# A change to a kernel

A Trainium2 kernel in raw Bass. Each change is traced through the code before it is run; then its result is given, and at the end why.

## The inputs

From the reference program:

~~~python
kernel_name = 'mk_gnn_preln_d2_gnn_r8_5fbe4b'
~~~

The reference program's inputs, by name, type and shape:

~~~text
x: float32 [1250, 512]
src: int32 [40000]
dst: int32 [40000]
edge_attr_512: float32 [40000, 512]
L0_gnn_Wm: float32 [512, 512]
L0_gnn_bm: float32 [512]
L0_gnn_Wu: float32 [512, 1024]
L0_gnn_bu: float32 [512]
L0_gnn_gamma: float32 [512]
L0_gnn_beta: float32 [512]
L1_gnn_W1: float32 [512, 1024]
L1_gnn_b1: float32 [1024]
L1_gnn_W2: float32 [1024, 512]
L1_gnn_b2: float32 [512]
L1_gnn_eps: float32 [1]
~~~

## The kernel

This version passes the check below. Parts that the changes do not touch are left out, as marked.

~~~python
from contextlib import ExitStack
import concourse.bass as bass
from concourse import mybir
F32 = mybir.dt.float32
F32R = mybir.dt.float32r
BF16 = mybir.dt.bfloat16
I32 = mybir.dt.int32
U16 = mybir.dt.uint16
ALU = mybir.AluOpType
ACT = mybir.ActivationFunctionType
AX = mybir.AxisListType
P = 128
# ... lines 13 to 16 left out
TURNS = 2
W = 22
# ... lines 19 to 25 stand in the diff
def gnn_kernel(nc, x, src, dst, edge, Wm, bm, Wu, bu, gamma, beta, W1, b1, W2, b2, eps, out):
    N, D = x.shape
    E = edge.shape[0]
    HID = W1.shape[1]
    NT = -(-N // P)
    NP = NT * P
    TAIL = N - (NT - 1) * P
    FC = D // P
    KC = HID // P
    GE = SUB * P
    NG = -(-E // GE)
    ETAIL = E - (NG - 1) * GE
    GP = NG + 1
    HB = NT
    KW = HB * W
    AW = NP + W
# ... lines 42 to 71 stand in the diff
    CONV_AT = FULL + 1
    PIECE_AT = FULL + 2
# ... lines 74 to 79 left out
    assert IN_LOOP <= 2 * NT and HAS_AT[-1] < NG and DEG_AT < OUT_AT and len(FOLD_AT) == HB - 1
    assert len(BIAS_AT) == NT and all(BIAS_AT[b] <= HAS_AT[b] for b in range(NT))
# ... lines 82 to 84 left out
    def place(name, shape, dt, offset=None):
        size = mybir.dt.size(dt)
        for n in shape[1:]:
            size *= n
        if offset is None:
            offset = at[0]
            at[0] += -(-size // 32) * 32
        return nc.alloc_sbuf_tensor_at(name, shape, dt, offset=offset), offset
# ... lines 93 to 106 stand in the diff
    bmB, _ = place("bmB", [P, FC, QUAD], F32, hh_at + 18432)
    onesP, _ = place("onesP", [P, P], F32, hh_at + 18944)
    acc, _ = place("acc", [P, NP], U16, w1_at)
    Dsum, _ = place("Dsum", [P, NP], F32, w1_at + NP * 2)
    TB = 3
    xt = [place(f"xt{i}", [P, D], F32, w1_at + i * 2048)[0] for i in range(TB)]
    PAIRS = -(-NG // 2)
    stream_at = at[0]
    ea = [place(f"ea{s}", [P, SUB, D], F32)[0] for s in range(SLOTS)]
    oneD = [place(f"oneD{s}", [P, SUB, W], F32)[0] for s in range(SUM_HOTS)]
    packed_sums = [place(f"packed_sums{s}", [P, D // 2], F32)[0] for s in range(TURNS)]
    turned_sums = [place(f"turned_sums{s}", [P, D // 2], F32)[0] for s in range(TURNS)]
    oneK = [place("oneK0", [P, 2, 2, KW, 2], BF16)[0]]
    at[0] = -(-at[0] // 64) * 64
    ARc, arc_at = place("ARc", [P, NT, 512], F32R)
    ARd, _ = place("ARd", [P, NT, 256], F32R, arc_at + NT * 256 * 4)
    AR, _ = place("AR", [P, NT, NP], F32R, stream_at)
    hid, _ = place("hid", [P, KC, NP], F32, stream_at)
# ... lines 125 to 128 left out
    dst_i, _ = place("dst_i", [P, GE], I32, arc_at + 8 * GE * 4)
    src_i, _ = place("src_i", [P, GE], I32, arc_at + 9 * GE * 4)
# ... lines 131 to 135 left out
    genE, _ = place("genE", [P, SUB, D], F32, arc_at)
# ... lines 137 to 140 left out
    rest, _ = place("rest", [P, D], F32, idx_at)
# ... lines 142 to 144 left out
    parts, _ = place("parts", [P, 2, D], F32, gen_at)
    genD, _ = place("genD", [P, SUB, P], F32, gen_at)
    genS, _ = place("genS", [P, SUB, P], BF16, gen_at + SUB * P * 4)
    genK, _ = place("genK", [P, SUB, P], BF16, gen_at + SUB * P * 6)
    idxT["hit"], _ = place("T_hit", [P, SUB, GP], F32, gen_at + SUB * P * 8)
    assert SUB * P * 8 + SUB * GP * 4 <= TB * 2048
    iotaF, _ = place("iotaF", [P, P], F32)
    iotaP, _ = place("iotaP", [P, 256, 2], BF16)
    ident, _ = place("ident", [P, P], F32)
    gammaB, _ = place("gammaB", [P, D], F32)
    buB, bu_at = place("buB", [P, D], F32)
    betaB, _ = place("betaB", [P, D], F32, bu_at)
    cbB, cb_at = place("cbB", [P, D], F32)
    b2B, _ = place("b2B", [P, D], F32, cb_at)
    pid, _ = place("pid", [P, 1], F32)
    onesF, _ = place("onesF", [P, 1], F32)
    mhalf, _ = place("mhalf", [P, NT], F32)
    bmC, _ = place("bmC", [P, FC], F32)
    b1C, _ = place("b1C", [P, KC], F32)
    epsC, epsC_at = place("epsC", [P, 1], F32)
    eps1, _ = place("eps1", [P, 1], F32)
    warm, _ = place("warm", [P, 1], F32, epsC_at)
    m4, _ = place("m4", [P, 4], F32)
    offs, _ = place("offs", [P, 4], U16)
    offrow, _ = place("offrow", [1, NG * 4], U16)
    most, _ = place("most", [P, 1], F32)
    most1_f, _ = place("most1_f", [1, 1], F32)
    most1, _ = place("most1", [1, 1], I32)
    nunc_f, _ = place("nunc_f", [1, 2], F32)
    nunc, _ = place("nunc", [1, 2], I32)
    stats, _ = place("stats", [P, NT, 6], F32)
    mv, _ = place("mv", [P, NT, 2], F32)
    mv2, _ = place("mv2", [P, NT, 2], F32)
    ve, _ = place("ve", [P, NT], F32)
    ve2, _ = place("ve2", [P, NT], F32)
    rs, _ = place("rs", [P, NT], F32)
    rs2, _ = place("rs2", [P, NT], F32)
    rs0, _ = place("rs0", [P, NT], F32)
    nb0, _ = place("nb0", [P, NT], F32)
    nb, _ = place("nb", [P, NT], F32)
    degs, _ = place("degs", [P, NT], F32)
    rdeg, _ = place("rdeg", [P, NT], F32)
    has, _ = place("has", [P, NT], F32)
    assert at[0] <= nc.sbuf_usable_end, at[0] - nc.sbuf_usable_end
    ctx = ExitStack()
    with ctx:
        ps = ctx.enter_context(nc.psum_tensor("ps", [P, 8, 512], F32))
        def sem(name):
            return ctx.enter_context(nc.semaphore(name))
        add_step = sem("add_step")
        agg_done = sem("agg_done")
        banks_zero = sem("banks_zero")
# ... lines 197 to 202 stand in the diff
        c_mm = sem("c_mm")
        cb_done = sem("cb_done")
        centered = sem("centered")
        consts = sem("consts")
# ... lines 207 to 210 left out
        ct_done = sem("ct_done")
# ... lines 212 to 249 left out
        ln0 = sem("ln0")
# ... lines 251 to 257 left out
        offs_in = sem("offs_in")
# ... lines 259 to 262 left out
        prep = sem("prep")
# ... lines 264 to 274 left out
        sums_zero = sem("sums_zero")
# ... lines 276 to 288 left out
        wu1_in = sem("wu1_in")
        wu2_in = [sem(f"wu2_in{half}") for half in range(2)]
        wuT_done = sem("wuT_done")
# ... lines 292 to 295 left out
        x_in = sem("x_in")
# ... lines 297 to 303 left out
        edge_tail = edge[(NG - 1) * GE:E, :].rearrange("(p j) d -> p j d", j=2)
        TP = ETAIL // 2
        GEN = NG * (1 + HB)
        @block.sync
        def _(sp):
            sp.wait_ge(pads_set, 2)
# ... lines 310 to 316 stand in the diff
                    sp.wait_ge(sums_done, n - SLOTS + 1)
                if n < NG - 1:
                    sp.dma_start(ea[n % SLOTS][:].rearrange("p (h j) d -> p h j d", h=2), edge_g[n]).then_inc(ea_in[n % SLOTS], 16)
                else:
                    sp.dma_start(ea[n % SLOTS][0:TP, 0:2, :], edge_tail).then_inc(ea_in[n % SLOTS], 16)
                if n == 1:
# ... lines 323 to 328 stand in the diff
                if n == SMALL_AT:
                    sp.dma_start(b1C[:], b1.rearrange("(k p) -> p k", p=P), allow_slow_non_contiguous=True).then_inc(small_in, 16)
                if n == SMALL_AT + 4:
                    sp.dma_start(epsC[:], eps.rearrange("(a d) -> a d", a=1).broadcast_to([P, 1])).then_inc(small_in, 16)
                if n == SMALL_AT + 8:
                    sp.dma_start(gammaB[:], gamma.rearrange("(a d) -> a d", a=1).broadcast_to([P, D])).then_inc(late_in, 16)
                if n == GEN_AT + 2:
                    sp.wait_ge(prep, PREP_ALL)
                    uncovered = sp.value_load(nunc[0:1, 0:1], min_val=0, max_val=2 * E)
# ... lines 338 to 348 left out
            sp.dma_start(betaB[:], beta.rearrange("(a d) -> a d", a=1).broadcast_to([P, D])).then_inc(late_in, 16)
            sp.wait_ge(deg_step, 3 + NT)
            sp.dma_start(b2B[:], b2.rearrange("(a d) -> a d", a=1).broadcast_to([P, D])).then_inc(late_in, 16)
# ... lines 352 to 365 left out
            for b in range(NT):
                rows = P if b < NT - 1 else TAIL
                sp.wait_ge(y_done, b + 1)
                sp.dma_start(out[b * P:b * P + rows, :], U[0:rows, b, :]).then_inc(stored, 16)
            sp.wait_ge(stored, 16 * NT)
        @block.gpsimd
        def _(pool):
            nc.gpsimd.memset(dst_i[:], NP - 1).then_inc(pads_set, 1)
            nc.gpsimd.memset(src_i[:], 0).then_inc(pads_set, 1)
            nc.gpsimd.iota(iotaF[:], [[1, P]], base=0, channel_multiplier=0, allow_small_or_imprecise_dtypes=True).then_inc(consts, 1)
            nc.gpsimd.iota(pid[:], [[1, 1]], base=0, channel_multiplier=1, allow_small_or_imprecise_dtypes=True).then_inc(consts, 1)
            nc.gpsimd.memset(mhalf[:], -0.5).then_inc(consts, 1)
            nc.gpsimd.memset(onesF[:], 1.0).then_inc(consts, 1)
            nc.gpsimd.memset(offs[:], 0).then_inc(consts, 1)
            nc.gpsimd.memset(X[:, NT - 1, :], 0.0).then_inc(pads_set, 1)
            nc.gpsimd.iota(iotaP[:], [[1, 256], [0, 2]], base=0, channel_multiplier=0, allow_small_or_imprecise_dtypes=True).then_inc(consts, 1)
# ... lines 382 to 386 left out
            pool.wait_ge(consts, 3)
            pool.wait_ge(ve_ready, 1)
            nc.gpsimd.tensor_tensor(rs0[:], ve[:], mhalf[:], ALU.pow).then_inc(rs_ready, 1)
            def add_sums_of(n):
# ... lines 391 to 393 left out
                for half, first in enumerate((loaded[0] & 0xFFFF, loaded[0] >> 16)):
                    first = nc.s_assert_within(first, 0, NP - 1, skip_runtime_bounds_check_because="each is the least of indices of nodes")
                    cols = aggT[:, :, bass.ds(first, W)]
                    if half == 0:
                        pool.wait_ge(turned_out, n + 1)
                    if n > 0 or half > 0:
                        pool.wait_ge(early_step, n * 2 + half)
                    sums = turned_sums[n % TURNS][:].rearrange("p (f q) -> p f q", f=FC)[:, :, half * QUAD:half * QUAD + W]
                    nc.gpsimd.tensor_tensor(cols, sums, cols, ALU.add).then_inc(early_step, 1)
            pool.wait_ge(offs_in, 16)
            pool.wait_ge(sums_zero, 1)
# ... lines 405 to 416 left out
            with pool.Fori(0, NT) as b:
                t = U[:, bass.ds(b, 1), :]
                nc.gpsimd.tensor_tensor(t, t, b2B[:].rearrange("p (a d) -> p a d", a=1), ALU.add).then_inc(res_step, 1)
                pool.wait_ge(res_step, b * 3 + 1)
                nc.gpsimd.tensor_tensor(t, t, Hh[:, bass.ds(b, 1), :].bitcast(F32), ALU.add).then_inc(res_step, 1)
                pool.wait_ge(res_step, b * 3 + 2)
                nc.gpsimd.tensor_tensor(t, t, Hl[:, bass.ds(b, 1), :].bitcast(F32), ALU.add).then_inc(res_step, 1)
        @block.scalar
# ... lines 425 to 435 stand in the diff
            def zero_counts(first, last):
                words = A16[:, first:last, :].bitcast(F32)
                nc.scalar.activation(words, iotaF[:, 0:1].rearrange("p (a b) -> p a b", a=1).broadcast_to(list(words.shape)), ACT.Copy,
# ... lines 439 to 449 stand in the diff
                    act.wait_ge(turned, n - TURNS + 1)
                nc.scalar.copy(packed_sums[n % TURNS][:], ps[:, n % 2, 0:D // 2]).then_inc(packed_out, 1)
            def turned_copy(n):
# ... lines 453 to 455 left out
                nc.scalar.copy(turned_sums[n % TURNS][:], ps[:, 2 + n % 2, 0:D // 2]).then_inc(turned_out, 1)
            def h0(b):
                if b == 0:
                    act.wait_ge(nb_ready, 1)
                nc.scalar.activation(X[:, b, :], X[:, b, :], ACT.Relu, bias=nb0[:, b:b + 1], scale=rs0[:, b:b + 1]).then_inc(h0_ready, 1)
            def transposed_h0(b):
                act.wait_ge(hT_mm, b + 1)
                nc.scalar.copy(U[:, b, :], ps[:, ASIDE_BANK["transpose", b], :]).then_inc(hT_done, 1)
            def u1_out(b):
                act.wait_ge(u1_mm, b + 1)
                nc.scalar.copy(U[:, b, :], ps[:, ASIDE_BANK["u1", b], :]).then_inc(u1_done, 1)
# ... lines 467 to 472 stand in the diff
                act.wait_ge(h0_ready, b + 1)
                nc.scalar.copy(Hh[:, b, :], X[:, b, :]).then_inc(hi0_ready, 1)
            def piece_conv(i):
# ... lines 476 to 481 left out
                    act.wait_ge(piece_mm, 2 * NT)
# ... lines 483 to 489 stand in the diff
                for b in range(NT):
                    if U_AT[b][FC - 1] == n - 1:
                        u1_out(b)
                if n < EARLY:
# ... lines 494 to 507 stand in the diff
                        h0(b)
# ... lines 509 to 513 left out
            nc.scalar.activation(eps1[:], epsC[:], ACT.Copy, bias=1.0).then_inc(eps_ready, 1)
# ... lines 515 to 519 left out
            large = act.value_load(most1[0:1, 0:1], min_val=0, max_val=E + P)
# ... lines 521 to 527 left out
            def full_conv(c):
                nc.scalar.copy(AR[:, c, :], A16[:, c, 0:NP]).then_inc(conv, 1)
            def h0_again(b):
# ... lines 531 to 533 left out
                nc.scalar.activation(h0t[b % TB][:], xt[b % TB][:], ACT.Relu, bias=nb0[:, b:b + 1], scale=rs0[:, b:b + 1]).then_inc(h0t_ready, 1)
# ... lines 535 to 537 left out
            def h1(b):
                act.wait_ge(nb2_ready, b + 1)
                act.wait_ge(piece_mm, 2 * NT + b + 1)
                nc.scalar.activation(X[:, b, :], U[:, b, :], ACT.Relu, bias=nb[:, b:b + 1], scale=rs2[:, b:b + 1]).then_inc(h1_ready, 1)
            def h1_high(b):
                act.wait_ge(h1_ready, b + 1)
                nc.scalar.copy(Hh[:, b, :], X[:, b, :]).then_inc(hi1_ready, 1)
            def h1T(b):
                act.wait_ge(h1T_mm, b + 1)
                act.wait_ge(c_mm, b + 1)
                nc.scalar.activation(aggT[:, :, b * P:(b + 1) * P], ps[:, 6 + b % 2, :].rearrange("p (f n) -> p f n", f=FC),
                                     ACT.Copy, scale=eps1[:, 0:1]).then_inc(h1T_done, 1)
# ... lines 550 to 562 left out
            def hidden(start, cols, n):
                for k in range(KC):
                    act.wait_ge(hid_mm, n * KC + k + 1)
                    nc.scalar.activation(hid[:, k, bass.ds(start, cols)], ps[:, CHUNK_BANK[k % 4], 0:cols], ACT.Relu,
                                         bias=b1C[:, k:k + 1]).then_inc(hid_done, 1)
            with act.Fori(0, NQ - 1) as q:
                hidden(q * 512, 512, q)
            hidden(QS[-1][0], N - QS[-1][0], NQ - 1)
        @block.vector
        def _(dve):
            V = nc.vector
            count = [0]
            def step(ins):
                count[0] += 1
                ins.then_inc(prep, 1)
                dve.wait_ge(prep, count[0])
            V.memset(ps[:, 0:2, 0:256], 0.0).then_inc(banks_zero, 1)
            dve.wait_ge(consts, 2)
            V.tensor_scalar(ident[:], iotaF[:], pid[:, 0:1], None, ALU.is_equal).then_inc(ident_ready, 1)
            dve.wait_ge(idx_in, 64)
            G = slice(0, NG)
            def halves(t):
# ... lines 585 to 601 stand in the diff
            step(V.tensor_reduce(m4[G, 2:3], big[G, :], AX.X, ALU.add))
            step(V.tensor_copy(offs[G, 2:3], m4[G, 2:3]))
            assert count[0] == PREP_OFFS
# ... lines 605 to 612 left out
            def sums_hots(n):
                if n >= SUM_HOTS:
                    dve.wait_ge(sums_done, n - SUM_HOTS + 1)
                n1 = idxT["srel"][:, :, n:n + 1].broadcast_to([P, SUB, W])
                V.tensor_tensor(oneD[n % SUM_HOTS][:], iotaF[:, 0:W].rearrange("p (a n) -> p a n", a=1).broadcast_to([P, SUB, W]), n1,
# ... lines 618 to 636 left out
            def add_counts(m, half, first):
                cols = A16[:, :, bass.ds(first, W)]
                if half == 0:
                    dve.wait_ge(counts_done, m + 1)
                if m > 0 or half > 0:
                    dve.wait_ge(add_step, m * 2 + half)
                V.tensor_tensor(cols, ps[:, 4 + m % 2, half * KW:(half + 1) * KW].rearrange("p (h w) -> p h w", w=W), cols, ALU.add).then_inc(add_step, 1)
            def turn_blocks(n):
# ... lines 645 to 649 left out
                V.transpose(turned_sums[n % TURNS][:], ps[:, n % 2, 0:D // 2]).then_inc(blocks_turned, 1)
            def add_sums_of(n, half, first):
                cols = aggT[:, :, bass.ds(first, W)]
# ... lines 653 to 660 left out
            def bias_out():
                dve.wait_ge(ct_mm, FC + 1)
                V.tensor_copy(cbB[:], ps[:, ASIDE_BANK["product", FC], :]).then_inc(cb_done, 1)
            def add_bias(b):
# ... lines 665 to 667 left out
                V.tensor_tensor(U[:, b, :], U[:, b, :], buB[:], ALU.add).then_inc(bu_added, 1)
            def low_h0(b):
                dve.wait_ge(hi0_ready, b + 1)
                dve.wait_ge(hT_mm, b + 1)
                V.tensor_tensor(Hl[:, b, :], X[:, b, :], Hh[:, b, :].bitcast(F32), ALU.subtract).then_inc(low0_ready, 1)
            def fold(c):
                if c > 1:
                    dve.wait_ge(fold_step, c - 1)
                here = A16[:, c, 0:NP]
# ... lines 677 to 680 left out
                V.tensor_tensor(Dsum[:] if c == HB - 1 else acc[:], before, here, ALU.add).then_inc(fold_step, 1)
            def degrees():
                dve.wait_ge(deg_mm, 1)
                V.tensor_reduce(most1_f[0:1, 0:1], ps[0:1, DEG_BANK, 256:256 + P], AX.X, ALU.max).then_inc(most_ready, 1)
# ... lines 685 to 690 left out
            def has_bias(b):
# ... lines 692 to 695 left out
                V.scalar_tensor_tensor(U[:, b, :], cbB[:], has[:, b:b + 1], U[:, b, :], ALU.mult, ALU.add).then_inc(deg_step, 1)
            def piece_out(q, f):
                start, cols = QS[q]
                part = aggT[:, f, start:start + cols]
                V.tensor_tensor(part, ps[:, 4 + f, 0:cols], part, ALU.add).then_inc(agg_done, 1)
# ... lines 701 to 703 left out
            dve.wait_ge(consts, 6)
# ... lines 705 to 709 left out
                key_hots(p)
                source_hots(p)
# ... lines 712 to 727 stand in the diff
                if n > EARLY:
                    turn_blocks(n - 1)
# ... lines 730 to 732 left out
                for m in COUNTS[n]:
# ... lines 734 to 738 left out
                    elif ahead < PAIRS:
# ... lines 740 to 743 left out
                if n == OUT_AT:
# ... lines 745 to 748 left out
                    dve.wait_ge(agg_done, FC)
                if n > EARLY:
                    for half in range(2):
                        add_sums_of(n - 1, half, sum_first[half])
                if n < len(MOMENTS):
# ... lines 754 to 762 stand in the diff
                    bias_out()
                for b in range(NT):
                    if HH_AT[b] == n:
                        low_h0(b)
                for c in range(1, HB):
                    if FOLD_AT[c - 1] == n:
                        fold(c)
                if n == FOLD_AT[-1] + 1:
                    dve.wait_ge(fold_step, HB - 1)
                    V.tensor_reduce(most[:], Dsum[:], AX.X, ALU.max).then_inc(fold_step, 1)
# ... lines 773 to 780 left out
                if n == GEN_AT:
                    dve.wait_ge(add_step, COUNTED[n] * 2)
                    uncovered = dve.value_load(nunc[0:1, 0:1], min_val=0, max_val=2 * E)
                    with dve.If(uncovered > 0):
                        dve.wait_ge(early_step, n * 2)
                        V.tensor_scalar(valid[G, :], dst_f[G, :], 1.0, None, ALU.add).then_inc(gen_prep, 1)
                        V.memset(idxT["hit"][:], 0.0).then_inc(gen_out, 1)
                        dve.wait_ge(gen_prep, 1)
                        V.tensor_tensor(big[G, :], valid[G, :], big[G, :], ALU.mult).then_inc(gen_prep, 1)
                        dve.wait_ge(gen_prep, 2)
                        V.tensor_scalar(big[G, :], big[G, :], 1.0, None, ALU.subtract).then_inc(gen_prep, 1)
# ... lines 792 to 798 left out
                        with dve.Fori(0, NT) as b:
                            with dve.Fori(0, NG) as g:
# ... lines 801 to 805 left out
                                V.tensor_tensor(aggT[:, :, bass.ds(b * P, P)], ps[:, 7, :].rearrange("p (f n) -> p f n", f=FC),
                                                aggT[:, :, bass.ds(b * P, P)], ALU.add).then_inc(gen_add, 1)
                                dve.wait_ge(gen_add, b * GEN + g + 1)
                            with dve.Fori(0, HB) as h:
                                V.tensor_scalar(idxT["hit"][:, :, 0:NG], idxT["hi"][:, :, 0:NG], 0.0, None, ALU.is_equal).then_inc(gen_step, 1)
                                with dve.Fori(0, NG) as g:
                                    dve.wait_ge(gen_step, b * (2 * HB + 2) + h * 2 + 1)
# ... lines 813 to 837 left out
            def extra(layer):
                done = layer * NX * NT
                with dve.Fori(0, NX) as q:
                    with dve.Fori(0, NT) as c:
                        cols = bass.ds(q * XW, XW)
# ... lines 843 to 848 left out
                        for f in range(FC):
                            part = aggT[:, f, cols]
                            last = V.tensor_tensor(part, ps[:, CHUNK_BANK[f], 0:XW], part, ALU.add)
# ... lines 852 to 858 left out
            def packed(first):
                return ps[:, first:first + 2, :].rearrange("p k (g n) -> p (k g) n", g=2)
            def add_sums(products, start):
                part = aggT[:, :, start:start + products.shape[-1]]
                return V.tensor_tensor(part, products, part, ALU.add)
            def update(b):
                dve.wait_ge(c_mm, b + 1)
                V.scalar_tensor_tensor(tt[b % TB][:], ps[:, 2 + b % 2, :], rdeg[:, b:b + 1], U[:, b, :], ALU.mult, ALU.add).then_inc(t_ready, 1)
            def add_h0(b):
                dve.wait_ge(g_ready, b + 1)
                dve.wait_ge(h0t_ready, b + 1)
                V.tensor_tensor(tt[b % TB][:], tt[b % TB][:], h0t[b % TB][:], ALU.add).then_inc(o_sum, 1)
            def o_moments(b):
                dve.wait_ge(o_sum, b + 1)
                V.bn_stats(stats[:, b, :], tt[b % TB][:]).then_inc(o_stats, 1)
            def o_moments2(b):
                dve.wait_ge(o_stats, b + 1)
                V.bn_aggr(mv[:, b, :], stats[:, b, :]).then_inc(o_aggr, 1)
            def o_variance(b):
                dve.wait_ge(o_aggr, b + 1)
                V.tensor_scalar(ve[:, b:b + 1], mv[:, b, 1:2], EPS, None, ALU.add).then_inc(ve1_ready, 1)
            def center(b):
                dve.wait_ge(o_aggr, b + 1)
                V.scalar_tensor_tensor(tt[b % TB][:], tt[b % TB][:], mv[:, b, 0:1], gammaB[:], ALU.subtract, ALU.mult).then_inc(centered, 1)
            def add_beta(b):
                dve.wait_ge(h0t_ready, b + 1)
                V.tensor_tensor(xt[b % TB][:], xt[b % TB][:], betaB[:], ALU.add).then_inc(xb_ready, 1)
            def add_x(b):
# ... lines 887 to 889 left out
                V.scalar_tensor_tensor(U[:, b, :], tt[b % TB][:], rs[:, b:b + 1], xt[b % TB][:], ALU.mult, ALU.add).then_inc(x1_ready, 1)
            def x1_moments(b):
                dve.wait_ge(x1_ready, b + 1)
                V.bn_stats(stats[:, b, :], U[:, b, :]).then_inc(x1_stats, 1)
            def x1_moments2(b):
                dve.wait_ge(x1_stats, b + 1)
                V.bn_aggr(mv2[:, b, :], stats[:, b, :]).then_inc(x1_aggr, 1)
            def x1_variance(b):
                dve.wait_ge(x1_aggr, b + 1)
                V.tensor_scalar(ve2[:, b:b + 1], mv2[:, b, 1:2], EPS, None, ALU.add).then_inc(ve2_ready, 1)
            def shift(b):
                dve.wait_ge(rs2_ready, b + 1)
                V.scalar_tensor_tensor(nb[:, b:b + 1], mv2[:, b, 0:1], -1.0, rs2[:, b:b + 1], ALU.mult, ALU.mult).then_inc(nb2_ready, 1)
            def low_h1(b):
                dve.wait_ge(hi1_ready, b + 1)
                dve.wait_ge(h1T_mm, b + 1)
                V.tensor_tensor(Hl[:, b, :], X[:, b, :], Hh[:, b, :].bitcast(F32), ALU.subtract).then_inc(split1, 1)
            dve.wait_ge(late_in, 48)
            dve.wait_ge(deg_step, 3 + NT)
            STEPS = [(update, 0), (center, 2), (add_h0, 1), (add_x, 2), (o_moments, 1), (shift, 3), (x1_moments, 2), (add_beta, 1), (o_moments2, 1),
                     (x1_moments2, 2), (o_variance, 1), (x1_variance, 2), (low_h1, 4)]
# ... lines 911 to 922 stand in the diff
                        part = aggT[:, f:f + 2, 0:512]
                        last = V.tensor_tensor(part, ps[:, CHUNK_BANK[f]:CHUNK_BANK[f] + 2, :], part, ALU.add)
                    last.then_inc(rst_done, 1)
                    continue
                add_sums(products, start).then_inc(rst_done, 1)
# ... lines 928 to 931 left out
            for b in range(NT):
# ... lines 933 to 935 left out
                V.tensor_tensor(U[0:rows, b, :], ps[0:rows, 6 + b % 2, :], U[0:rows, b, :], ALU.add).then_inc(y_done, 1)
        @block.tensor
        def _(pe):
            T = nc.tensor
            pe.wait_ge(ident_ready, 1)
# ... lines 941 to 959 stand in the diff
                    last.then_inc(ct_mm, 1)
            def bias_parts():
                pe.wait_ge(bmB_done, 3)
                for m in range(FC):
                    last = T.matmul(ps[m * QUAD:(m + 1) * QUAD, ASIDE_BANK["product", FC], :], bmB[:, m, :], Wu2T[:, m, :], start=True, stop=True)
                last.then_inc(bm_mm, 1)
            def bias_product():
                pe.wait_ge(bm_out, 1)
                T.matmul(ps[:, ASIDE_BANK["product", FC], :], onesP[:], bm_parts[:], start=True, stop=True).then_inc(ct_mm, 1)
            def transpose_indices(mine, to, ready):
                for j in range(SUB):
                    cols = slice((j // 2) * (GE // 2) + j % 2, (j // 2 + 1) * (GE // 2), 2)
                    last = T.transpose(ps[:, to, j * GP:j * GP + NG], mine[0:NG, cols], ident[0:NG, 0:NG])
# ... lines 973 to 984 stand in the diff
            def sums(n):
# ... lines 986 to 990 left out
                elif n >= 2:
                    pe.wait_ge(blocks_turned, n - 1 - EARLY)
                if n < EARLY:
                    for j in range(2):
                        for g in range(2):
                            for q in range(2):
# ... lines 997 to 999 left out
                                last = T.matmul(to.rearrange("p (c d) -> p c d", c=2), oneD[h][:, g * 2 + j, :], data,
# ... lines 1001 to 1020 left out
            def turn(n):
# ... lines 1022 to 1024 left out
                for c in range(2):
                    last = T.transpose(ps[:, 2 + n % 2, c * P:(c + 1) * P], packed_sums[n % TURNS][:, c * P:(c + 1) * P], ident[:])
                last.then_inc(turned, 1)
            def degree_products():
                pe.wait_ge(fold_step, HB)
                T.transpose(ps[0:1, DEG_BANK, 256:256 + P], most[:], ident[:])
                for d in range(NT):
                    last = T.matmul(ps[:, DEG_BANK, 384 + d:385 + d], Dsum[:, d * P:(d + 1) * P], onesF[:, 0:1], start=True, stop=True)
                last.then_inc(deg_mm, 1)
            def transpose_h0(b):
                pe.wait_ge(h0_ready, b + 1)
                for f in range(FC):
# ... lines 1037 to 1042 stand in the diff
                    quarter.then_inc(u1_mm, 1)
            def bank_free(what):
                kind, k = what
                if kind == "product" and k < FC:
                    pe.wait_ge(ct_done, k + 1)
                elif kind == "product":
# ... lines 1049 to 1054 stand in the diff
                order = ASIDE_ORDER.index((kind, k))
# ... lines 1056 to 1066 stand in the diff
                if chunk == "A":
# ... lines 1068 to 1074 stand in the diff
                    for what in ASIDE_ORDER[-2:]:
                        bank_free(what)
                if q == 0:
                    pe.wait_ge(low0_ready, c + 1)
# ... lines 1079 to 1085 stand in the diff
                        pe.wait_ge(add_step, 2 * NG)
# ... lines 1087 to 1093 stand in the diff
            for n in range(NG):
                sums(n)
# ... lines 1096 to 1099 left out
                for m in COUNTS[n]:
                    counts(m)
                for b in range(NT):
# ... lines 1103 to 1111 stand in the diff
                    aside(*ASIDE[n])
                if n == GEN_AT:
                    pe.wait_ge(prep, PREP_ALL)
                    uncovered = pe.value_load(nunc[0:1, 0:1], min_val=0, max_val=2 * E)
                    with pe.If(uncovered > 0):
                        for what in ASIDE_ORDER[:ASIDE_ORDER.index(ASIDE[max(k for k in ASIDE if k < GEN_AT)]) + 1][-2:]:
                            bank_free(what)
                        pe.wait_ge(gen_prep, 3)
                        for q, mine in enumerate((hi_f, big)):
                            transpose_indices(mine, 6 + q, gen_turned)
                        pe.wait_ge(gen_out, 3)
                        T.sem_inc(gen_mm, 1)
# ... lines 1124 to 1154 left out
            with pe.If(large > COUNT_MAX):
                pe.wait_ge(sum_step, 2 * (NG - EARLY))
                pe.wait_ge(agg_done, 2 * FC)
                extra(0)
            def times_A(b, chunk):
                pe.wait_ge(split1, b + 1)
                pe.wait_ge(conv, b + 1)
                start, cols = NODES[chunk]
# ... lines 1163 to 1270 left out
~~~

## The check

Each version is built for the chip and then run in the instruction-level simulator with its race detector on. The run must end, and the outputs must be finite and agree with the reference within bounds. A version can fail by a data race, a semaphore race, a deadlock, NaN or inf, wrong values, a read of memory that it has not written, or a refusal by the build. The simulator fills memory that was never written with NaN and refuses most reads of bytes that still belong to an earlier tile. The race detector takes semaphore waits and drains, with what follows from them, as order. Queue order serves between TensorE's matmuls and transposes, except in the row-tile case below; on another engine it does not order a compute instruction's write after an earlier compute instruction's read, whatever the distance. It also counts as data races, when nothing orders them, two engines on one PSUM bank and 32-partition quadrant, reads included; two matmuls from different row tiles of one tiling mode into one bank and quadrant; and two Pool instructions in which different Q7 cores both read or both write the same 16 partitions, the cores being counted from each operand's start partition. A wait on an engine's compute instruction covers its earlier compute instructions. Most reads of SBUF or PSUM bytes last written under another tensor's name are refused, padding included.

## Change 1, to the kernel above

~~~diff
--- before.py
+++ after.py
@@ -19,7 +19,7 @@
 QUAD = 32
 EPS = 1e-5
 COUNT_MAX = 4096
-PREP_SPANS = 4
+PREP_FIRSTS = 3
 PREP_KEYS = 11
 PREP_OFFS = 15
 PREP_ALL = 17
@@ -42,30 +42,33 @@
     SWD = NP + QUAD
     QS = [(0, 512), (512, 512), (1024, 256)]
     NQ = len(QS)
+    LAST = N - QS[-1][0]
     XW = 256
     NX = NP // XW
     WU_ORDER = list(range(FC, 2 * FC)) + list(range(FC))
     assert ETAIL % 2 == 0 and ETAIL <= GE // 2 and D == GE and FC == 4 and sum(n for _, n in QS) == NP
     assert len(QS) == 3 and QS[2][1] * 2 == 512 and KW <= 256 and NT == 10
-    EAGER = 2
-    MOMENTS = [(0, 3), (3, 6), (6, NT)]
+    EAGER = FC - 1
+    MOMENTS = [(0, 3), (3, 5)]
+    BY_ACT = slice(5, NT)
     COUNTED = [min(NG, (4 * (n + 1) + 2) // 3) for n in range(NG)]
     COUNTS = [list(range(COUNTED[n - 1] if n else 0, COUNTED[n])) for n in range(NG)]
     FULL = COUNTED.index(NG)
-    PRODUCT_AT = {k: (k - EAGER) * 2 for k in range(EAGER, FC)}
-    BIAS_PRODUCT_AT = [48, 51]
-    H0_AT = list(range(4, 4 + NT))
-    T_AT = [5, 6, 9, 12] + list(range(15, 15 + 6 * (NT - 4), 6))
-    QUARTERS = [n for n in range(7, FULL) if len(COUNTS[n]) == 1 or (n % 6 == 0 and 12 < n < 48) or n == 54]
+    LATE_PRODUCT_AT = [0, 1]
+    WU1_AT = [2, 3, 4, 5]
+    BIAS_PRODUCT_AT = [51, 57]
+    H0_AT = list(range(5, 5 + NT))
+    T_AT = [6, 7, 9, 12] + list(range(15, 15 + 6 * (NT - 4), 6))
+    QUARTERS = [n for n in range(8, FULL) if len(COUNTS[n]) == 1 or (n % 6 == 0 and 12 < n)]
     U_AT = [QUARTERS[b * FC:(b + 1) * FC] for b in range(NT)]
     HH_AT = [FULL + b for b in range(NT)]
-    ASIDE = {PRODUCT_AT[k]: ("product", k) for k in PRODUCT_AT} | {BIAS_PRODUCT_AT[0]: ("product", FC)}
+    ASIDE = {LATE_PRODUCT_AT[0]: ("product", EAGER), BIAS_PRODUCT_AT[0]: ("product", FC)} | {n: ("wu1", j) for j, n in enumerate(WU1_AT)}
     ASIDE |= {T_AT[b]: ("transpose", b) for b in range(NT)} | {U_AT[b][0]: ("u1", b) for b in range(NT)}
     ASIDE_ORDER = [("product", k) for k in range(EAGER)] + [ASIDE[n] for n in sorted(ASIDE)]
     ASIDE_BANK = {what: 6 + n % 2 for n, what in enumerate(ASIDE_ORDER)}
     GEN_AT = U_AT[4][FC - 1]
     SMALL_AT = 16
-    assert len(ASIDE) == FC + 1 - EAGER + 2 * NT and not set(QUARTERS) & set(T_AT + BIAS_PRODUCT_AT) and len(QUARTERS) == FC * NT and QUARTERS[-1] < FULL and GEN_AT + 1 == U_AT[5][0]
+    assert len(ASIDE) == 2 + FC + 2 * NT and len(QUARTERS) == FC * NT and QUARTERS[-1] < FULL and GEN_AT + 1 in ASIDE
     assert all(T_AT[b] + 2 <= U_AT[b][0] for b in range(NT)) and GEN_AT not in ASIDE
     EARLY = FULL + 1
     FOLD_AT = [EARLY] + list(range(EARLY, EARLY + HB - 2))
@@ -93,14 +96,15 @@
     X, x_at = place("X", [P, NT, D], F32)
     Hl, _ = place("Hl", [P, NT, D], F32R, x_at)
     Hh, hh_at = place("Hh", [P, NT, D], F32R)
-    U, _ = place("U", [P, NT, D], F32)
+    U, u_at = place("U", [P, NT, D], F32)
     A16, a16_at = place("A16", [P, HB, AW], U16)
     aggT, agg_at = place("aggT", [P, FC, SWD], F32)
     Wu1T, w1_at = place("Wu1T", [P, FC, D], F32)
     CT, _ = place("CT", [P, FC, D], F32)
     W1s, _ = place("W1s", [P, FC, HID], F32, w1_at)
     W2s, _ = place("W2s", [P, KC, D], F32, a16_at)
-    WuN, _ = place("WuN", [P, FC, 2 * D], F32, agg_at)
+    Wu2N, _ = place("Wu2N", [P, FC, D], F32, agg_at)
+    Wu1N, _ = place("Wu1N", [P, FC, D], F32, u_at)
     WmN, _ = place("WmN", [P, FC, D], F32, hh_at)
     Wu2T, _ = place("Wu2T", [P, FC, D], F32, hh_at + 8192)
     bm_parts, _ = place("bm_parts", [P, D], F32, hh_at + 16384)
@@ -197,6 +201,9 @@
         bm_in = sem("bm_in")
         bm_mm = sem("bm_mm")
         bm_out = sem("bm_out")
+        x_sums = sem("x_sums")
+        x_means = sem("x_means")
+        x_squares = sem("x_squares")
         bmB_done = sem("bmB_done")
         bu_added = sem("bu_added")
         bu_in = sem("bu_in")
@@ -310,7 +317,6 @@
             for t, a in ((dst_i, dst), (src_i, src)):
                 sp.dma_start(t[0:NG - 1, :], a[0:(NG - 1) * GE].rearrange("(g e) -> g e", e=GE)).then_inc(idx_in, 16)
                 sp.dma_start(t[NG - 1:NG, 0:ETAIL], a[(NG - 1) * GE:E].rearrange("(g e) -> g e", g=1)).then_inc(idx_in, 16)
-            sp.dma_start(WuN[:, :, 0:D], Wu[:, 0:D].rearrange("(o p) i -> p o i", p=P)).then_inc(wu1_in, 16)
             sp.dma_start(WmN[:], Wm.rearrange("(m p) i -> p m i", p=P)).then_inc(wm_in, 16)
             for n in range(NG):
                 if n >= SLOTS:
@@ -323,6 +329,7 @@
                     sp.wait_ge(pads_set, 3)
                     sp.dma_start(X[:, 0:NT - 1, :], x[0:(NT - 1) * P, :].rearrange("(b p) d -> p b d", p=P)).then_inc(x_in, 16)
                     sp.dma_start(X[0:TAIL, NT - 1, :], x[(NT - 1) * P:N, :]).then_inc(x_in, 16)
+                    sp.dma_start(Wu1N[:], Wu[:, 0:D].rearrange("(o p) i -> p o i", p=P)).then_inc(wu1_in, 16)
                     sp.dma_start(bmC[:], bm.rearrange("(m p) -> p m", p=P), allow_slow_non_contiguous=True).then_inc(bm_in, 16)
                 if n == SLOTS - 1:
                     sp.dma_start(buB[:], bu.rearrange("(a d) -> a d", a=1).broadcast_to([P, D])).then_inc(bu_in, 16)
@@ -425,11 +432,14 @@
         def _(act):
             for half in range(2):
                 cols = slice(D + half * D // 2, D + (half + 1) * D // 2)
-                act.dma_start(WuN[:, :, cols], Wu[:, cols].rearrange("(o p) i -> p o i", p=P)).then_inc(wu2_in[half], 16)
+                act.dma_start(Wu2N[:, :, half * D // 2:(half + 1) * D // 2], Wu[:, cols].rearrange("(o p) i -> p o i", p=P)).then_inc(wu2_in[half], 16)
             def wuT(n):
                 k = WU_ORDER[n]
                 act.wait_ge(wuT_mm, n + 1)
-                nc.scalar.copy(Wu1T[:, k, :] if k < FC else Wu2T[:, k - FC, :], ps[:, 6 + n % 2, :]).then_inc(wuT_done, 1)
+                if k < FC:
+                    nc.scalar.copy(Wu1T[:, k, :], ps[:, ASIDE_BANK["wu1", k], :]).then_inc(wuT_done, 1)
+                else:
+                    nc.scalar.copy(Wu2T[:, k - FC, :], ps[:, 6 + n % 2, :]).then_inc(wuT_done, 1)
             def product_out(k):
                 act.wait_ge(ct_mm, k + 1)
                 nc.scalar.copy(CT[:, k, :], ps[:, ASIDE_BANK["product", k], :]).then_inc(ct_done, 1)
@@ -439,11 +449,12 @@
                                      scale=0.0).then_inc(counts_zero, 1)
             act.wait_ge(consts, 1)
             zero_counts(0, HB // 2)
-            for n in range(2 * FC):
+            for n in range(FC):
                 wuT(n)
-            act.wait_ge(prep, PREP_OFFS)
-            act.dma_start(offrow[:].rearrange("a (g k) -> a g k", k=4), offs[0:NG, :]).then_inc(offs_in, 16)
-            zero_counts(HB // 2, HB)
+            offs_row = offrow[:].rearrange("a (g k) -> a g k", k=4)
+            act.wait_ge(prep, PREP_FIRSTS)
+            act.dma_start(offs_row[:, :, 0:2], offs[0:NG, 0:2]).then_inc(offs_in, 16)
+            nc.scalar.activation(aggT[:], iotaF[:, 0:1].rearrange("p (a b) -> p a b", a=1).broadcast_to([P, FC, SWD]), ACT.Copy, scale=0.0).then_inc(sums_zero, 1)
             def packed_copy(n):
                 act.wait_ge(sums_done, n + 1)
                 if n >= TURNS:
@@ -467,6 +478,14 @@
             def bias_parts_out():
                 act.wait_ge(bm_mm, 1)
                 nc.scalar.copy(bm_parts[:], ps[:, ASIDE_BANK["product", FC], :]).then_inc(bm_out, 1)
+            def sums_of_x():
+                act.wait_ge(x_in, 32)
+                for b in range(*BY_ACT.indices(NT)):
+                    nc.scalar.activation(U[:, b, :], X[:, b, :], ACT.Copy, accum_out=stats[:, b, 0:1]).then_inc(x_sums, 1)
+            def squares_of_x():
+                act.wait_ge(x_means, 1)
+                for b in range(*BY_ACT.indices(NT)):
+                    nc.scalar.activation(U[:, b, :], X[:, b, :], ACT.Square, bias=stats[:, b, 1:2], accum_out=stats[:, b, 2:3]).then_inc(x_squares, 1)
             def high_h0(b):
                 if b == 0:
                     act.wait_ge(ct_mm, FC + 1)
@@ -483,7 +502,9 @@
                 start, cols = QS[q]
                 nc.scalar.copy((ARd if q == 2 else ARc)[:, c, :], A16[:, c, start:start + cols]).then_inc(piece_ready, 1)
             product_out(0)
-            nc.scalar.activation(aggT[:], iotaF[:, 0:1].rearrange("p (a b) -> p a b", a=1).broadcast_to([P, FC, SWD]), ACT.Copy, scale=0.0).then_inc(sums_zero, 1)
+            act.wait_ge(prep, PREP_OFFS)
+            act.dma_start(offs_row[:, :, 2:4], offs[0:NG, 2:4]).then_inc(offs_in, 16)
+            zero_counts(HB // 2, HB)
             for k in range(1, EAGER):
                 product_out(k)
             for n in range(NG):
@@ -494,14 +515,19 @@
                     packed_copy(n)
                 if 0 < n <= EARLY:
                     turned_copy(n - 1)
-                for k in PRODUCT_AT:
-                    if PRODUCT_AT[k] + 1 == n - 1:
-                        product_out(k)
-                if BIAS_PRODUCT_AT[0] == n - 1:
+                if n == 0:
+                    sums_of_x()
+                if n - 1 == LATE_PRODUCT_AT[1]:
+                    product_out(EAGER)
+                if n == 2:
+                    squares_of_x()
+                if n - 1 == BIAS_PRODUCT_AT[0]:
                     bias_parts_out()
                 if n - 1 in ASIDE:
                     kind, k = ASIDE[n - 1]
-                    if kind == "transpose":
+                    if kind == "wu1":
+                        wuT(FC + k)
+                    elif kind == "transpose":
                         transposed_h0(k)
                 for b in range(NT):
                     if H0_AT[b] == n:
@@ -585,17 +611,17 @@
                 return t[G, :].rearrange("g (h p) -> g h p", h=2)
             step(V.tensor_copy(dst_f[G, :], dst_i[G, :]))
             step(V.tensor_reduce(m4[G, 0:2], halves(dst_f), AX.X, ALU.min))
+            dve.wait_ge(consts, 5)
+            step(V.tensor_copy(offs[G, 0:2], m4[G, 0:2]))
+            assert count[0] == PREP_FIRSTS
             step(V.tensor_tensor(halves(srel), halves(dst_f), m4[G, 0:2].rearrange("g (h a) -> g h a", a=1).broadcast_to([NG, 2, GE // 2]), ALU.subtract))
             step(V.tensor_scalar(hi_f[G, :].bitcast(I32), src_i[G, :], 7, None, ALU.logical_shift_right))
-            assert count[0] == PREP_SPANS
             step(V.tensor_scalar(src_i[G, :], src_i[G, :], P - 1, None, ALU.bitwise_and))
             step(V.tensor_copy(hi_f[G, :], hi_f[G, :].bitcast(I32)))
             step(V.scalar_tensor_tensor(key[G, :], hi_f[G, :], float(W), srel[G, :], ALU.mult, ALU.add))
             step(V.tensor_scalar(tmpf[G, :], srel[G, :], float(W), 4096.0, ALU.is_ge, ALU.mult))
             step(V.tensor_tensor(key[G, :], key[G, :], tmpf[G, :], ALU.add))
             step(V.tensor_copy(lo_f[G, :], src_i[G, :]))
-            dve.wait_ge(consts, 5)
-            step(V.tensor_copy(offs[G, 0:2], m4[G, 0:2]))
             assert count[0] == PREP_KEYS
             step(V.tensor_scalar(valid[G, :], dst_f[G, :], float(N), None, ALU.is_lt))
             step(V.scalar_tensor_tensor(big[G, :], srel[G, :], float(W), valid[G, :], ALU.is_ge, ALU.mult))
@@ -712,16 +738,24 @@
             def x_moments(first, last):
                 for b in range(first, last):
                     V.bn_stats(stats[:, b, :], X[:, b, :]).then_inc(ln0, 1)
+            def x_means_by_act():
+                dve.wait_ge(x_sums, NT - BY_ACT.start)
+                V.tensor_scalar(stats[:, BY_ACT, 1], stats[:, BY_ACT, 0], -1.0 / D, None, ALU.mult).then_inc(x_means, 1)
+                V.tensor_scalar(mv[:, BY_ACT, 0], stats[:, BY_ACT, 0], 1.0 / D, None, ALU.mult).then_inc(ln0, 1)
             def x_variances():
-                dve.wait_ge(ln0, NT)
-                for b in range(NT):
+                dve.wait_ge(ln0, BY_ACT.start)
+                for b in range(BY_ACT.start):
                     V.bn_aggr(mv[:, b, :], stats[:, b, :]).then_inc(ln0, 1)
-                dve.wait_ge(ln0, 2 * NT)
+                dve.wait_ge(x_squares, NT - BY_ACT.start)
+                V.tensor_scalar(mv[:, BY_ACT, 1], stats[:, BY_ACT, 2], 1.0 / D, None, ALU.mult).then_inc(ln0, 1)
+                dve.wait_ge(ln0, 2 * BY_ACT.start + 2)
                 V.tensor_scalar(ve[:], mv[:, :, 1], EPS, None, ALU.add).then_inc(ve_ready, 1)
+            def uncovered_edges():
+                dve.wait_ge(offs_in, 32)
+                step(V.tensor_reduce(nunc_f[0:1, 0:1], offrow[:].rearrange("a (g k) -> a k g", k=4)[:, 2, :], AX.X, ALU.add))
+                step(V.tensor_copy(nunc[0:1, 0:1], nunc_f[0:1, 0:1]))
+                assert count[0] == PREP_ALL
             dve.wait_ge(offs_in, 16)
-            step(V.tensor_reduce(nunc_f[0:1, 0:1], offrow[:].rearrange("a (g k) -> a k g", k=4)[:, 2, :], AX.X, ALU.add))
-            step(V.tensor_copy(nunc[0:1, 0:1], nunc_f[0:1, 0:1]))
-            assert count[0] == PREP_ALL
             dve.wait_ge(counts_zero, 2)
             count_first, sum_first = offsets(0), None
             for n in range(NG):
@@ -754,9 +788,13 @@
                     if n == 0:
                         dve.wait_ge(x_in, 32)
                     x_moments(*MOMENTS[n])
-                if n == len(MOMENTS) - 1:
+                if n == 1:
+                    x_means_by_act()
+                if n == 3:
                     x_variances()
-                if n == len(MOMENTS):
+                if n == 6:
+                    uncovered_edges()
+                if n == 4:
                     dve.wait_ge(rs_ready, 1)
                     V.scalar_tensor_tensor(nb0[:], mv[:, :, 0], -1.0, rs0[:], ALU.mult, ALU.mult).then_inc(nb_ready, 1)
                 if n - 1 == BIAS_PRODUCT_AT[1]:
@@ -911,12 +949,12 @@
             for k in range(NT + 5):
                 if k == 5:
                     dve.wait_ge(piece_mm, 3 * NT)
-                    add_sums(packed(0), QS[2][0]).then_inc(agg_done, 1)
+                    add_sums(packed(0)[:, :, 0:LAST], QS[2][0]).then_inc(agg_done, 1)
                 for work, lag in STEPS:
                     if 0 <= k - lag < NT:
                         work(k - lag)
             dve.wait_ge(h1T_done, NT)
-            for n, (products, start) in enumerate(((None, 0), (packed(2), QS[1][0]), (packed(6), QS[1][0] + 256), (packed(2), QS[2][0]))):
+            for n, (products, start) in enumerate(((None, 0), (packed(2), QS[1][0]), (packed(6), QS[1][0] + 256), (packed(2)[:, :, 0:LAST], QS[2][0]))):
                 dve.wait_ge(rst_mm, n + 1)
                 if n == 0:
                     for f in (0, 2):
@@ -941,19 +979,20 @@
             def transpose_wu(n):
                 k = WU_ORDER[n]
                 for o in range(FC):
-                    last = T.transpose(ps[:, 6 + n % 2, o * P:(o + 1) * P], WuN[:, o, k * P:(k + 1) * P], ident[:])
+                    if k < FC:
+                        last = T.transpose(ps[:, ASIDE_BANK["wu1", k], o * P:(o + 1) * P], Wu1N[:, o, k * P:(k + 1) * P], ident[:])
+                    else:
+                        last = T.transpose(ps[:, 6 + n % 2, o * P:(o + 1) * P], Wu2N[:, o, (k - FC) * P:(k - FC + 1) * P], ident[:])
                 last.then_inc(wuT_mm, 1)
-            for n in range(2 * FC):
+            for n in range(FC):
                 if n == 0 or n == FC // 2:
                     pe.wait_ge(wu2_in[n // (FC // 2)], 16)
-                if n == FC:
-                    pe.wait_ge(wu1_in, 16)
                 if n >= 2:
                     pe.wait_ge(wuT_done, n - 1)
                 transpose_wu(n)
             def product(k, first=0, count=FC):
-                if k < 2:
-                    pe.wait_ge(wuT_done, 2 * FC - 1 + k)
+                if k == 0:
+                    pe.wait_ge(wuT_done, FC)
                 for m in range(first, first + count):
                     last = T.matmul(ps[:, ASIDE_BANK["product", k], :], WmN[:, m, k * P:(k + 1) * P], Wu2T[:, m, :], start=m == 0, stop=m == FC - 1)
                 if first + count == FC:
@@ -973,12 +1012,12 @@
                 last.then_inc(ready, 1)
             pe.wait_ge(wm_in, 16)
             product(0)
+            product(1)
             pe.wait_ge(prep, PREP_KEYS)
             for q, mine in enumerate((srel, key, lo_f)):
                 transpose_indices(mine, 2 + q, idxT_mm)
-            for k in range(1, EAGER):
-                if k >= 2:
-                    pe.wait_ge(ct_done, k - 1)
+            for k in range(2, EAGER):
+                pe.wait_ge(ct_done, k - 1)
                 product(k)
             pe.wait_ge(idxT_done, 3)
             pe.wait_ge(banks_zero, 1)
@@ -1037,6 +1076,8 @@
                     last = T.transpose(ps[:, ASIDE_BANK["transpose", b], f * P:(f + 1) * P], X[:, b, f * P:(f + 1) * P], ident[:])
                 last.then_inc(hT_mm, 1)
             def u1(b, f):
+                if b == 0:
+                    pe.wait_ge(wuT_done, 2 * FC)
                 pe.wait_ge(hT_done, b + 1)
                 quarter = T.matmul(ps[:, ASIDE_BANK["u1", b], :], U[:, b, f * P:(f + 1) * P], Wu1T[:, f, :], start=f == 0, stop=f == FC - 1)
                 if f == FC - 1:
@@ -1049,6 +1090,8 @@
                     pe.wait_ge(cb_done, 1)
                 elif kind == "transpose":
                     pe.wait_ge(hT_done, k + 1)
+                elif kind == "wu1":
+                    pe.wait_ge(wuT_done, FC + k + 1)
                 else:
                     pe.wait_ge(u1_done, k + 1)
             def aside(kind, k):
@@ -1056,11 +1099,15 @@
                 if order >= 2:
                     bank_free(ASIDE_ORDER[order - 2])
                 if kind == "product" and k < FC:
-                    product(k, 0, 2)
+                    product(k, 0, FC // 2)
                 elif kind == "product":
                     bias_parts()
                 elif kind == "transpose":
                     transpose_h0(k)
+                elif kind == "wu1":
+                    if k == 0:
+                        pe.wait_ge(wu1_in, 16)
+                    transpose_wu(FC + k)
                 else:
                     u1(k, 0)
             def bank(chunk, f, cols):
@@ -1068,7 +1115,7 @@
                     return ps[:, CHUNK_BANK[f], 0:cols]
                 first = {"B": 2, "C": 6, "E": 2, "D": 0}[chunk]
                 return ps[:, first + f // 2, (f % 2) * 256:(f % 2) * 256 + cols]
-            NODES = {"A": QS[0], "D": QS[2], "E": QS[2], "B": (QS[1][0], 256), "C": (QS[1][0] + 256, 256)}
+            NODES = {"A": QS[0], "D": (QS[2][0], LAST), "E": (QS[2][0], LAST), "B": (QS[1][0], 256), "C": (QS[1][0] + 256, 256)}
             def piece(i):
                 q, c = PIECES[i]
                 if c == 0 and q == 0:
@@ -1079,7 +1126,7 @@
                 if c == 0 and q == 2:
                     pe.wait_ge(sum_step, 2 * (NG - EARLY))
                 pe.wait_ge(piece_ready, i + 1)
-                start, cols = QS[q]
+                start, cols = NODES["D"] if q == 2 else QS[q]
                 for f in range(FC):
                     rows = slice(f * P, (f + 1) * P)
                     if c == 0 and q == 0 and f < 2:
@@ -1087,7 +1134,7 @@
                     if c == 0 and q == 1:
                         pe.wait_ge(agg_done, f + 1)
                     to = bank("D", f, cols) if q == 2 else ps[:, 4 + f, 0:cols]
-                    here = (ARd if q == 2 else ARc)[:, c, :]
+                    here = (ARd if q == 2 else ARc)[:, c, 0:cols]
                     T.matmul(to, Hh[:, c, rows], here, start=c == 0 and (q < 2 or f % 2 == 0), stop=False)
                     last = T.matmul(to, Hl[:, c, rows], here, start=False, stop=c == NT - 1 and (q < 2 or f % 2 == 1))
                 last.then_inc(piece_mm, 1)
@@ -1103,9 +1150,8 @@
                     for f in range(1, FC):
                         if U_AT[b][f] == n:
                             u1(b, f)
-                for k in PRODUCT_AT:
-                    if PRODUCT_AT[k] + 1 == n:
-                        product(k, 2, 2)
+                if n == LATE_PRODUCT_AT[1]:
+                    product(EAGER, FC // 2, FC // 2)
                 if n == BIAS_PRODUCT_AT[1]:
                     bias_product()
                 if n in ASIDE:
~~~

### Trace

1. Hunks in order.
- Constants: `PREP_FIRSTS = 3` replaces `PREP_SPANS`.
- Schedule: `LAST`, `EAGER` 3, `MOMENTS`, `BY_ACT` 5..9, `WU1_AT` 2..5, `T_AT`, `QUARTERS`, `BIAS_PRODUCT_AT` and the aside asserts.
- Placement: `WuN` becomes `Wu2N` at `agg_at` and `Wu1N` at `u_at`.
- Semaphores: `x_sums`, `x_means`, `x_squares` are added.
- SP: the Wu1 load moves to trip 1.
- ACT: `offs` goes out in two DMAs, both on `offs_in`. The zeroing is reordered, and sums and squares of x are added.
- DVE: `offs[0:2]` is written early, moments are shared with ACT, and the uncovered count moves to trip 6.
- DVE and PE: the last piece is narrowed to `LAST` columns.
- PE: wu1 transposes become asides, and products 0 and 1 run together.

2. Are the new weight tensors safe? `Wu1N` takes 4*512*4 = 8192 bytes, which is U blocks 0..3. The ACT scratch writes go to U blocks 5..9, so they are disjoint. The first write over `Wu1N` is `transposed_h0(0)` at ACT n=7, after `wuT(7)` at n=6 waited for `wuT_mm` 8. `Wu2N` lies under `aggT`. ACT zeroes `aggT` only after four `wuT` calls, the last waiting for `wuT_mm` 4. Both orders close on those waits.

3. Prep counts. Copy 1, reduce 2, `offs` copy 3 = `PREP_FIRSTS`. Eight more give 11 = `PREP_KEYS`. `dve.wait_ge(consts, 5)` now precedes the first write to `offs`, so Pool's memset is ordered before it. The two final steps bring `prep` to 17 at DVE n=6, before `GEN_AT` asks for it.

4. Moments. `ln0` gets 3 at n=0, then 2 plus 1 at n=1, so the wait for 5 covers the bn_stats results. Five bn_aggr and one scale make 12 = `2 * BY_ACT.start + 2`. ACT's `bias=stats[:, b, 1:2]` is written by DVE under `x_means`, which ACT awaits. The squares overwrite the U scratch after DVE waited for all five `x_sums` and ACT waited for `x_means`. `h0` rewrites X behind `nb_ready`, which follows `ve_ready` and so `x_squares`. The new operands are SBUF fp32 with [P,1] scalars.

5. Can `offs_in` be met by the wrong DMA? ACT issues `offs_row[:, :, 0:2]` and later, after `prep` 15, `offs_row[:, :, 2:4]`, each adding 16. Nothing printed makes ACT wait for the first before the second. DVE and Pool wait for 16. The Trainium skill (DMA: Bandwidth & Descriptors) states that completion is not FIFO per issuing engine, and that two in-flight DMAs on one semaphore can fill each other's count. On the machine this wait is ambiguous. Whether the detector reports it depends on how it treats two DMAs from one ACT queue. It stays a possible fault.

6. Narrowing. Columns 0..`LAST` are written by PE in the D and E banks, and DVE reads `packed(...)[:, :, 0:LAST]`, so the reads stay inside what was written. The remaining `aggT` columns were zeroed by ACT. `piece_out` uses banks 4+f; the q=2 result goes through `packed(0)` instead, so its full width is not reached there.

7. Early products and banks. `ASIDE_ORDER` starts with product 0, 1, 2 at orders 0, 1, 2 (banks 6, 7, 6). Then trip 0 is product 3 (order 3, bank 7), and trips 2..5 are wu1 0..3 (orders 4..7). Product 2 waits for `ct_done` 1. Product 3 waits through `bank_free` for `ct_done` 2, which ACT gives before its loop. wu1 0 waits for product 2's copy, also before the loop. wu1 1 waits for product 3's copy: the product finishes at PE n=1 and is copied at ACT n=2, while wu1 1 is at PE n=3. These progress.

8. The quarters by hand. `COUNTED[n] = (4(n+1)+2)//3` gives n=6: 10, 7: 11, 8: 12, 9: 14, 10: 15, 11: 16, 12: 18, 13: 19, 14: 20. So `len(COUNTS[n])` is 1 at 7, 8, 10, 11, 13, 14 and 2 at 9 and 12. The range now starts at 8, and 12 fails `12 < n`. `QUARTERS` begins 8, 10, 11, 13, 14, 16, 17, 18. Hence `U_AT[0] = [8, 10, 11, 13]`. Starting at 7, the former list gave [7, 8, 10, 11].

9. Which asides fall inside that span? `T_AT` is [6, 7, 9, 12, 15, ...]. Orders: T0 at 6 is 8 (bank 6), T1 at 7 is 9 (bank 7), u1 0 at 8 is 10 (bank 6), T2 at 9 is 11 (bank 7), T3 at 12 is 12 (bank 6). At PE n=12, `aside("transpose", 3)` runs `bank_free(ASIDE_ORDER[10])`, which is ("u1", 0), so the line is `pe.wait_ge(u1_done, 1)`.

10. Who raises `u1_done` to 1? ACT's `u1_out(0)` does, after `act.wait_ge(u1_mm, 1)`. `u1_mm` is raised only when `f == FC - 1`, by `u1(0, 3)`, which PE issues at n = `U_AT[0][3]` = 13. PE stands at n=12 in its own program order and cannot reach 13. That wait stands at ACT n=14. No other printed increment of `u1_done` exists. The cycle is PE(12) → ACT `u1_out(0)` → PE(13), on every schedule. In the former list the last quarter was at 11, before the aside at 12.

11. Do the asserts catch this? `T_AT[b] + 2 <= U_AT[b][0]` holds: 6+2 <= 8. Forty quarters result when FULL is 57 or 58. `GEN_AT` is `QUARTERS[19]` = 32, and 33 is in `T_AT`. None compares the end of a u1 group with the second aside after it, so the build does not stop here.

12. Later spans. u1 1 at 14..18 holds only T4 at 15. u1 8 at 48..52 holds only the bias parts at 51, and u1 9 begins at 53. Those waits look back to finished groups. Only u1 0 encloses two asides.

13. Weighing. The wait at PE n=12 can never be met, and this is certain. The shared `offs_in` comes earlier in time but depends on unordered DMA completion and on the detector's view of one queue, so it ranks second. The forecast is that the run stops in a deadlock, with a semaphore race report as the alternative.

Verdict before the run: it deadlocks (chance of passing: 3 in 100).

### Result

The version failed with a semaphore race.

~~~text
SemaphoreRace: DVE (I-2550) waits for semaphore $167 offs_in >= 16, which can be met by Activation (I-1712) (incremented it to 16) and also by Activation (I-1717) (incremented it to 32): on hardware the wait may pass after either.
~~~

## Trying a fix

Step 5 found it: I-1712 and I-1717 are ACT's two `offs_row` loads, both eligible for DVE's `offs_in >= 16`. ACT must await the first before issuing the second; that also serves Pool's wait. Steps 8 to 10 hold too, so `T_AT[3]` moves to 13.

~~~diff
--- before.py
+++ after.py
@@ -59,5 +59,5 @@
     BIAS_PRODUCT_AT = [51, 57]
     H0_AT = list(range(5, 5 + NT))
-    T_AT = [6, 7, 9, 12] + list(range(15, 15 + 6 * (NT - 4), 6))
+    T_AT = [6, 7, 9, 13] + list(range(15, 15 + 6 * (NT - 4), 6))
     QUARTERS = [n for n in range(8, FULL) if len(COUNTS[n]) == 1 or (n % 6 == 0 and 12 < n)]
     U_AT = [QUARTERS[b * FC:(b + 1) * FC] for b in range(NT)]
@@ -504,4 +504,5 @@
             product_out(0)
             act.wait_ge(prep, PREP_OFFS)
+            act.wait_ge(offs_in, 16)
             act.dma_start(offs_row[:, :, 2:4], offs[0:NG, 2:4]).then_inc(offs_in, 16)
             zero_counts(HB // 2, HB)
~~~

The second DMA's increments now follow the 16 that the first wait counts. At PE n=13 `u1(0, 3)` precedes the transpose aside, so ACT can raise `u1_done` at the head of n=14. The aside order, banks, `U_AT` and asserts are unchanged. ACT must still finish n=13, which likely needs only `turn(12)`, issued earlier by PE. Left-out lines around the shared moments, new overlays and narrowed columns could still hide a fault; passing is more likely than not. Chance of passing: 70 in 100.

The patched version passed the check.

The run confirms both edits together, though not on a chip; neither was tested alone. The wait cures the race and gives up the overlap of the two loads; `zero_counts(HB // 2, HB)` also stands behind it. "ACT must await the first" is too strong: a second semaphore would serve. "likely needs only `turn(12)`" guesses at left-out lines and omits `sums(13)`, which `packed_copy(13)` awaits; PE issues it earlier in that trip.

## Why change 1 failed

The message's own rule decides: a wait must not be satisfiable by either of two increments. A later increment is safe when it is ordered after the wait, or after the increments that the wait counts; here it was ordered after neither. Before the change one DMA carried all of `offs`, so `offs_in` received a single 16. DVE raises `prep` to 15 before its `offs_in` wait, and ACT did not wait for the first DMA, so nothing held the second half back.

A chip is exposed too. The Trainium skill (DMA: Bandwidth & Descriptors) says that two DMAs in flight on one semaphore can fill each other's count, and that an HWDGE DMA on k engines posts 16 − k at once. A wait for 16 may then pass before columns 0:2 have all landed, leaving stale window offsets. How often the two overlap is not run.

The trace in hindsight. Step 5 found the two DMAs, but step 13 ranked them below the deadlock as merely possible. Step 5 left open "how it treats two DMAs from one ACT queue". The check takes waits and drains as order, and step 5 itself saw no wait between the DMAs. It named `prep` 15 but did not ask who raises it: DVE does, before its `offs_in` wait, so the second DMA can be issued while that wait is still open. Step 13 also noted that this place comes earlier, since the wait stands before DVE's loop, yet put trip 12 first.

Steps 8 to 10 recount correctly. That deadlock was never reported, because the race stopped the check. The patched version lacks it: `U_AT[0]` stays [8, 10, 11, 13], and the transpose aside moves to 13, where PE issues the last quarter before the aside waits.

To carry over. When one DMA is split in two on the same semaphore, ask for each wait on the first threshold whether the second DMA's increments are ordered after that wait, or after the first DMA's full count, as the patch orders them; if neither holds, that is a semaphore race, even when one queue issues both.
